# A change to a kernel

A Trainium2 kernel in Tile for eight cores. Each change is traced through the code before it is run; then its result is given, and at the end why.

## The inputs

From the reference program:

~~~python
kernel_name = 'mk_xattn_ffn_d1_seqx_r4_fa5268'
~~~

The reference program's inputs, by name, type and shape, before any split over the cores:

~~~text
x: bfloat16 [16, 512, 256]
ctx_768: bfloat16 [16, 1601, 192]
L0_xattn_Wq: bfloat16 [256, 256]
L0_xattn_Wk: bfloat16 [192, 256]
L0_xattn_Wv: bfloat16 [192, 256]
L0_xattn_Wo: bfloat16 [256, 256]
L0_xattn_bo: bfloat16 [256]
L0_ffn_w_gate: bfloat16 [704, 256]
L0_ffn_w_up: bfloat16 [704, 256]
L0_ffn_w_down: bfloat16 [256, 704]
~~~

## The kernel

This version passes the check below. Lines that stand in the diff are not repeated here, as marked.

~~~python
from concourse import mybir
import concourse.bass as bass
from concourse.masks import make_identity
A = mybir.AluOpType
AF = mybir.ActivationFunctionType
AX = mybir.AxisListType
F32 = mybir.dt.float32
BF = mybir.dt.bfloat16
I32 = mybir.dt.int32
PSUM = bass.MemoryType.PSUM
B = 2
N = 512
M = 1601
NCH = 13
MT = 65
D = 256
C = 192
FF = 704
# ... lines 19 to 52 stand in the diff
        self.ident_f = k.tile([128, 128], F32, name="ident_f")
        self.mhalf = k.tile([128, 4], F32, name="mhalf")
        nc.gpsimd.memset(self.mhalf[:], -0.5)
        make_identity(nc, self.ident_b[:])
        nc.gpsimd.tensor_copy(out=self.ident_f[:], in_=self.ident_b[:])
        self.wz = k.tile([128, 512], BF, name="wz")
        nc.vector.memset(self.wz[:], 0.0)
    def load(self):
        nc, k, ins = self.nc, self.keep, self.ins
        self.xs, self.cs = [], []
        for b in range(B):
            self.xs.append(k.tile([128, 4, D], BF, name=f"xs{b}"))
            self.cs.append(k.tile([128, NCH, C], BF, name=f"cs{b}"))
        self.wq_r = k.tile([128, 2, D], BF, name="wq_r")
        self.wk_r = k.tile([128, 2, D], BF, name="wk_r")
        self.wv = k.tile([128, 2, D], BF, name="wv")
        self.wo = k.tile([128, 2, D], BF, name="wo")
        self.bo = k.tile([128, D], BF, name="bo")
        def ld_x(b, eng):
            eng.dma_start(out=self.xs[b][:], in_=ins["x"][b].rearrange("(t p) d -> p t d", p=128))
        def ld_c(b, eng, eng2):
            src = ins["ctx_768"][b][0:1536].rearrange("(p c) k -> p c k", c=12)
            for i, e in ((0, eng), (1, eng2)):
                e.dma_start(out=self.cs[b][:, 6 * i:6 * i + 6, :], in_=src[:, 6 * i:6 * i + 6, :])
            eng2.dma_start(out=self.cs[b][0:MT, 12, :], in_=ins["ctx_768"][b][1536:M])
        ld_x(0, nc.sync)
        ld_c(0, nc.scalar, nc.sync)
        nc.scalar.dma_start(out=self.wk_r[:, 0, :], in_=ins["L0_xattn_Wk"][0:128])
        nc.scalar.dma_start(out=self.wk_r[64:128, 1, :], in_=ins["L0_xattn_Wk"][128:C])
        nc.sync.dma_start(out=self.wq_r[:], in_=ins["L0_xattn_Wq"][:, :].rearrange("(k p) e -> p k e", p=128))
        nc.scalar.dma_start(out=self.wv[:, 0, :], in_=ins["L0_xattn_Wv"][0:128])
        nc.vector.memset(self.wv[0:64, 1, :], 0.0)
        nc.scalar.dma_start(out=self.wv[64:128, 1, :], in_=ins["L0_xattn_Wv"][128:C])
        ld_x(1, nc.sync)
        ld_c(1, nc.sync, nc.sync)
        nc.sync.dma_start(out=self.wo[:], in_=ins["L0_xattn_Wo"][:, :].rearrange("(k p) e -> p k e", p=128))
        nc.sync.dma_start(out=self.bo[:], in_=ins["L0_xattn_bo"][:].unsqueeze(0).to_broadcast([128, D]))
        self.wg_r = k.tile([128, 6, D], BF, name="wg_r")
        self.wu_r = k.tile([128, 6, D], BF, name="wu_r")
        self.wd_r = k.tile([128, 2, FF], BF, name="wd_r")
        for t, nm in ((self.wg_r, "L0_ffn_w_gate"), (self.wu_r, "L0_ffn_w_up")):
            nc.sync.dma_start(out=t[:, 0:5, :], in_=ins[nm][0:640].rearrange("(i p) k -> p i k", p=128))
            nc.sync.dma_start(out=t[0:64, 5, :], in_=ins[nm][640:FF])
        nc.sync.dma_start(out=self.wd_r[:], in_=ins["L0_ffn_w_down"][:, :].rearrange("(i p) k -> p i k", p=128))
    def pads(self):
        nc, k = self.nc, self.keep
        self.wq = k.tile([128, 2, 16, 32], BF, name="wq")
        self.wk = k.tile([128, 2, 16, 32], BF, name="wk")
        nc.vector.memset(self.wk[:], 0.0)
        nc.vector.memset(self.wq[:], 0.0)
        nc.vector.tensor_copy(out=self.wk[:, 0, :, 0:16], in_=self.wk_r[:, 0, :].rearrange("p (h d) -> p h d", d=16))
        nc.vector.tensor_copy(out=self.wk[64:128, 1, :, 0:16], in_=self.wk_r[64:128, 1, :].rearrange("p (h d) -> p h d", d=16))
        for i in range(2):
            nc.vector.tensor_scalar(out=self.wq[:, i, :, 0:16], in0=self.wq_r[:, i, :].rearrange("p (h d) -> p h d", d=16),
                                    scalar1=0.25, scalar2=None, op0=A.mult)
        self.va = [k.tile([128, NCH, 16, 17], BF, name=f"va{b}") for b in range(B)]
        for b in range(B):
            nc.gpsimd.memset(self.va[b][:, :, :, 16:17], 1.0)
    def ln(self, src, P, T, dst, tag):
        nc, w = self.nc, self.work
        st = w.tile([128, T, 6], F32, name="ln_st" + tag, tag="ln_st" + tag)
# ... lines 114 to 134 stand in the diff
        cT0, cT1 = self.cT[b] = (self.work.tile([128, M], BF, name="cT0", tag="cT0", bufs=1),
                                 self.work.tile([128, M], BF, name="cT1", tag="cT1", bufs=1))
        for part, (dst, w0, pw) in enumerate(((cT0, 0, 128), (cT1, 64, 128))):
            for c0 in range(0, NCH, 8):
                ps = self.ps_m([128, 1024], BF)
# ... lines 140 to 146 stand in the diff
                yield
    def x_T(self, b):
# ... lines 149 to 160 stand in the diff
        nc, k = self.nc, self.keep
        cT0, cT1 = self.cT[b]
        xT = self.xT[b]
        qt = self.qT[b][g] = k.tile([128, N], BF, name=f"qT{b}{g}")
# ... lines 165 to 176 stand in the diff
        nc = self.nc
# ... lines 178 to 184 stand in the diff
        nc = self.nc
        cT0, cT1 = self.cT[b]
        for c0 in range(0, NCH, 2):
            nc2 = min(2, NCH - c0)
            ps = self.ps_m([128, 512], F32)
# ... lines 190 to 197 stand in the diff
            yield
    def phase(self, b, n0, W):
        per = 512 // W
        for sg in range(4 // per):
            pairs = [(sg * per + gl, c) for c in range(NCH) for gl in range(per)]
# ... lines 203 to 213 stand in the diff
                g, c = bk["pairs"][q]
                nc.tensor.matmul(s[:, i * 512 + q * W:i * 512 + (q + 1) * W], lhsT=self.kT[bk["b"]][r, g, c * 128:c * 128 + 128],
                                 rhs=self.qT[bk["b"]][g][r, bk["n0"]:bk["n0"] + W], start=True, stop=True)
        return s
    def exp(self, un, s):
        p = self.pp.tile([128, 1536], BF, name="p", tag="p")
        self.nc.scalar.activation(out=p[:, 0:512 * len(un)], in_=s[:, 0:512 * len(un)], func=AF.Exp)
        return p
    def av(self, un, p):
        nc = self.nc
        done = None
        W = un[0]["W"]
        per = 512 // W
        cut = next((i + 1 for i, bk in enumerate(un) if bk["last"] and bk["j"] == 3), len(un))
        for lo, hi in ((0, cut), (cut, len(un))):
            for q in range(per):
                for i in range(lo, hi):
                    bk = un[i]
                    j, b = bk["j"], bk["b"]
                    g, c = bk["pairs"][q]
                    mm = 128 if c < 12 else MT
                    gl = g % per
                    nc.tensor.matmul(self.o[32 * j:32 * j + 17, gl * W:(gl + 1) * W], lhsT=self.va[b][0:mm, c, 4 * g + j, :],
                                     rhs=p[0:mm, i * 512 + q * W:i * 512 + (q + 1) * W], start=bk["first"] and q == 0, stop=c == NCH - 1,
                                     skip_group_check=True)
            if hi > lo and un[hi - 1]["last"] and un[hi - 1]["j"] == 3:
                done = un[hi - 1]
                self.norm_a(done)
        return done
    def norm_a(self, bk):
        bk["os"] = os = self.work.tile([128, 512], F32, name="os", tag="os")
        self.nc.vector.tensor_copy(out=os[:], in_=self.o[:])
    def norm_b(self, bk):
        nc, w, os = self.nc, self.work, bk["os"]
        b, W, sg = bk["b"], bk["W"], bk["sg"]
        ps = self.ps_m([128, 512], F32)
        for t in range(4):
            nc.tensor.transpose(ps[:, t * 128:(t + 1) * 128], os[:, t * 128:(t + 1) * 128], self.ident_f[:])
        v = ps[:].rearrange("p (t h e) -> p t h e", t=4, h=4)
        rc = w.tile([128, 4, 4], F32, name="rc", tag="rc")
        nc.vector.reciprocal(out=rc[:], in_=v[:, :, :, 16])
        nt = W // 128
        per = 512 // W
        for gl in range(per):
            g = sg * per + gl
            t0 = bk["n0"] // 128
            for tl in range(nt):
                i = gl * nt + tl
                nc.vector.tensor_tensor(out=self.on[b][:, t0 + tl, 64 * g:64 * g + 64].rearrange("p (h d) -> p h d", d=16),
                                        in0=v[:, i, :, 0:16], in1=rc[:, i, :].unsqueeze(2).to_broadcast([128, 4, 16]), op=A.mult)
        yield
    def w_quant(self):
# ... lines 266 to 357 stand in the diff
        nc, tc = self.nc, self.tc
        mine, every = self.mine[b][:, t0:t0 + nt, :], self.every.tile([128, 8, nt * D], BF, name=f"every{b}{t0}")
        with tc.collective(replica_groups=[list(range(8))], shared_outs=[every[:]], sems=1) as cc:
            (recv,) = cc.sems
            cc.remote_dma_broadcast_einops(every[:], mine.rearrange("p t d -> p (t d)"), remote_sem=recv, repeat="R p f -> S p R f")
            cc.wait_inc(recv, 16, acquire=[every[:]])
        ov = self.out[:, :, :].rearrange("(r b) (t p) d -> b p r t d", b=B, p=128)[b]
        ev = every[:].rearrange("p r (t d) -> p r t d", t=nt)
        for r in range(8):
            nc.sync.dma_start(out=ov[:, r, t0:t0 + nt], in_=ev[:, r])
    def drain(self, gen):
        for _ in gen:
            pass
    def main(self):
        nc = self.nc
        stream = []
        for b, n0, W in ((0, 0, 512), (1, 0, 256), (1, 256, 128), (1, 384, 128)):
            stream += list(self.phase(b, n0, W))
        units = []
        while stream:
            nb = 2 if len(units) % 2 else 3
            while any(a["W"] != stream[0]["W"] for a in stream[:nb]):
# ... lines 380 to 437 stand in the diff
            if u:
                av(u - 1)
# ... lines 440 to 464 stand in the diff
        tc = self.tc
        with (
            tc.tile_pool(name="keep", bufs=1) as self.keep,
            tc.tile_pool(name="work", bufs=2) as self.work,
            tc.tile_pool(name="pp", bufs=4) as self.pp,
            tc.tile_pool(name="every", bufs=1) as self.every,
            tc.tile_pool(name="pso", bufs=1, space=PSUM) as self.pso,
            tc.tile_pool(name="psm", bufs=2, space=PSUM) as self.psm,
        ):
# ... lines 474 to 479 stand in the diff
                self.nc.vector.memset(self.kT[b][:, :, 1600:NCH * 128], 0.0)
            self.mine = [k.tile([128, 4, D], BF, name=f"mine{b}") for b in range(B)]
            self.on = [k.tile([128, 4, D], BF, name=f"on{b}") for b in range(B)]
            self.o = self.pso.tile([128, 512], F32, name="o")
            self.load()
            self.consts()
            self.nc.vector.memset(self.o[:], 0.0)
            self.pads()
            self.startup = True
            self.tail = False
            with tc.tile_pool(name="pst", bufs=5, space=PSUM) as self.psm_cur:
                for _ in range(10):
                    ps = self.ps_m([128, 512], F32)
                    self.nc.tensor.matmul(ps[:], lhsT=self.wz[:, 0:128], rhs=self.wz[:], start=True, stop=True)
                self.drain(self.ctx_T(0))
                self.drain(self.x_T(0))
                self.drain(self.qk(0, 0))
                self.drain(self.k_tail(0))
                self.v0 = self.vproj(0)
                next(self.v0)
                next(self.v0)
            self.startup = False
            self.psm_cur = self.psm
            with tc.tile_pool(name="pss", bufs=1, space=PSUM, reuse_waits="tile") as self.pss:
                with tc.manual_schedule(engines={mybir.EngineType.PE, mybir.EngineType.Activation}):
                    done = self.main()
            self.tail = True
            with tc.tile_pool(name="pst2", bufs=5, space=PSUM, reuse_waits="tile") as self.psm_cur:
                self.drain(self.norm_b(done))
                self.drain(self.ffn(1, 3))
                self.gather(1, 2, 2)
def kernel(tc, ins, outs):
    Kern(tc, ins, outs).run()
~~~

## The check

Each version is built for the chip and then run in the instruction-level simulator with its race detector on. The run must end, and the outputs must be finite and agree with the reference within bounds. A version can fail by a data race, a semaphore race, a deadlock, NaN or inf, wrong values, a read of memory that it has not written, or a refusal by the build. The simulator fills memory that was never written with NaN and refuses most reads of bytes that still belong to an earlier tile. Tile gives a tile its slot at its first write; tiles of one tag take their slots in the order in which the code first writes them, while other ready work may be reordered; a deadlock over slots is found when the kernel is built.

## Change 1, to the kernel above

~~~diff
--- before.py
+++ after.py
@@ -19,34 +19,76 @@
 def input_shard_spec():
     core = ("core_a", "core_b", "hbm")
     return {"x": (core, None, None), "ctx_768": (core, None, None)}
+def elems(ap):
+    n = 1
+    for s in ap.shape[1:]:
+        n *= s
+    return n
+class Meter:
+    def __init__(self, eng, cost, key, rate):
+        self.eng, self.cost, self.key, self.rate = eng, cost, key, rate
+    def __getattr__(self, name):
+        fn = getattr(self.eng, name)
+        def call(*args, **kw):
+            out = kw.get("out", args[0] if args else None)
+            aps = [a for a in (out, kw.get("in_"), kw.get("in0"), kw.get("in1")) if hasattr(a, "shape")]
+            self.cost[self.key] += self.rate(name, out, aps)
+            return fn(*args, **kw)
+        return call
+def dve_rate(name, out, aps):
+    n = max(elems(a) for a in aps)
+    bf = all(a.dtype == BF for a in aps)
+    if name == "reciprocal":
+        r = 8.3
+    elif name in ("tensor_copy", "tensor_scalar", "memset"):
+        r = 0.3 if bf else 0.6
+    elif name == "tensor_tensor":
+        r = 0.55 if bf else 1.04
+    else:
+        r = 1.04
+    return 0.09 + n * r * 1e-3
+def pool_rate(name, out, aps):
+    return 0.1 + max(elems(a) for a in aps) * 2.1e-3
+def pe_rate(name, out, aps):
+    return elems(out)
 class Kern:
     def __init__(self, tc, ins, outs):
         self.tc, self.nc, self.ins, self.out = tc, tc.nc, ins, outs[0]
-    def quant(self, src, P, F, dst, pre, pool_tt):
-        nc, w = self.nc, self.work
+        self.cost = dict(dve=0.0, pool=0.0, pe=0, m=0)
+        self.V = Meter(tc.nc.vector, self.cost, "dve", dve_rate)
+        self.G = Meter(tc.nc.gpsimd, self.cost, "pool", pool_rate)
+        self.T = Meter(tc.nc.tensor, self.cost, "pe", pe_rate)
+    def quant(self, src, P, F, dst, pre, pool, sfx=""):
+        w, V, G = self.work, self.V, self.G
         nb = F // 16
         blk = lambda ap: ap.rearrange("p (b k) -> p b k", k=16)
         bc = lambda ap: ap.unsqueeze(2).to_broadcast([P, nb, 16])
-        tt = nc.gpsimd.tensor_tensor if pool_tt else nc.vector.tensor_tensor
-        am = w.tile([P, nb], F32, name="q_am", tag="q_am")
-        sc = w.tile([P, nb], F32, name="q_sc", tag="q_sc")
-        r = w.tile([P, nb], F32, name="q_r", tag="q_r")
-        v = w.tile([P, F], F32, name="q_v", tag="q_v")
-        e = w.tile([P, F], I32, name="q_e", tag="q_e", bufs=1)
-        m = w.tile([P, F], BF, name="q_m", tag="q_m")
-        t = w.tile([P, F], BF, name="q_t", tag="q_t")
-        q = w.tile([P, F], BF, name="q_q", tag="q_q")
-        nc.vector.tensor_reduce(out=am[:], in_=blk(src), axis=AX.X, op=A.max, apply_absolute_value=True)
-        nc.vector.tensor_scalar(out=sc[:], in0=am[:], scalar1=pre / 6.0, scalar2=1e-12, op0=A.mult, op1=A.max)
-        nc.vector.reciprocal(out=r[:], in_=sc[:])
-        nc.vector.tensor_scalar(out=r[:], in0=r[:], scalar1=pre * (1.0 - 2.0 ** -20), scalar2=None, op0=A.mult)
-        tt(out=blk(v[:]), in0=blk(src), in1=bc(r[:]), op=A.mult)
-        nc.vector.tensor_scalar(out=e[:], in0=v[:].bitcast(I32), scalar1=0x7F800000, scalar2=None, op0=A.bitwise_and)
-        nc.vector.tensor_scalar(out=m[:], in0=e[:].bitcast(F32), scalar1=1.0, scalar2=96.0, op0=A.max, op1=A.mult)
-        tt(out=t[:], in0=v[:], in1=m[:], op=A.add)
-        nc.vector.tensor_tensor(out=q[:], in0=t[:], in1=m[:], op=A.subtract)
-        tt = nc.gpsimd.tensor_tensor if pool_tt is True else nc.vector.tensor_tensor
-        tt(out=blk(dst), in0=blk(q[:]), in1=bc(sc[:]), op=A.mult)
+        am = w.tile([P, nb], F32, name="q_am", tag="q_am" + sfx, bufs=1 if sfx else 2)
+        sc = w.tile([P, nb], F32, name="q_sc", tag="q_sc" + sfx, bufs=1 if sfx else 2)
+        r = w.tile([P, nb], F32, name="q_r", tag="q_r" + sfx, bufs=1 if sfx else 2)
+        v = w.tile([P, F], F32, name="q_v", tag="q_v" + sfx, bufs=1 if sfx else 2)
+        e = w.tile([P, F], I32, name="q_e", tag="q_e" + sfx, bufs=1)
+        m = w.tile([P, F], BF, name="q_m", tag="q_m" + sfx, bufs=1 if sfx else 2)
+        t = w.tile([P, F], BF, name="q_t", tag="q_t" + sfx, bufs=1 if sfx else 2)
+        q = w.tile([P, F], BF, name="q_q", tag="q_q" + sfx, bufs=1 if sfx else 2)
+        V.tensor_reduce(out=am[:], in_=blk(src), axis=AX.X, op=A.max, apply_absolute_value=True)
+        V.tensor_scalar(out=sc[:], in0=am[:], scalar1=pre / 6.0, scalar2=1e-12, op0=A.mult, op1=A.max)
+        V.reciprocal(out=r[:], in_=sc[:])
+        V.tensor_scalar(out=r[:], in0=r[:], scalar1=pre * (1.0 - 2.0 ** -20), scalar2=None, op0=A.mult)
+        yield
+        (G if pool > 0 else V).tensor_tensor(out=blk(v[:]), in0=blk(src), in1=bc(r[:]), op=A.mult)
+        if pool > 0:
+            yield
+        V.tensor_scalar(out=e[:], in0=v[:].bitcast(I32), scalar1=0x7F800000, scalar2=None, op0=A.bitwise_and)
+        V.tensor_scalar(out=m[:], in0=e[:].bitcast(F32), scalar1=1.0, scalar2=96.0, op0=A.max, op1=A.mult)
+        yield
+        (G if pool > 1 else V).tensor_tensor(out=t[:], in0=v[:], in1=m[:], op=A.add)
+        if pool > 1:
+            yield
+        V.tensor_tensor(out=q[:], in0=t[:], in1=m[:], op=A.subtract)
+        if pool > 2:
+            yield
+        (G if pool > 2 else V).tensor_tensor(out=blk(dst), in0=blk(q[:]), in1=bc(sc[:]), op=A.mult)
     def consts(self):
         nc, k = self.nc, self.keep
         self.ident_b = k.tile([128, 128], BF, name="ident_b")
@@ -114,21 +156,24 @@
         mv = w.tile([128, T, 2], F32, name="ln_mv" + tag, tag="ln_mv" + tag)
         rs = w.tile([128, T], F32, name="ln_rs" + tag, tag="ln_rs" + tag)
         for t in range(T):
-            nc.vector.bn_stats(out=st[:, t, :], in_=src(t))
+            self.V.bn_stats(out=st[:, t, :], in_=src(t))
         for t in range(T):
-            nc.vector.bn_aggr(out=mv[:, t, :], in_=st[:, t, :])
-        nc.vector.tensor_scalar(out=rs[:], in0=mv[:, :, 1], scalar1=1e-5, scalar2=None, op0=A.add)
-        nc.gpsimd.tensor_tensor(out=rs[:], in0=rs[:], in1=self.mhalf[:, 0:T], op=A.pow)
+            self.V.bn_aggr(out=mv[:, t, :], in_=st[:, t, :])
+        self.V.tensor_scalar(out=rs[:], in0=mv[:, :, 1], scalar1=1e-5, scalar2=None, op0=A.add)
+        yield
+        self.G.tensor_tensor(out=rs[:], in0=rs[:], in1=self.mhalf[:, 0:T], op=A.pow)
+        yield
         for t in range(T):
-            nc.vector.tensor_scalar(out=dst(t), in0=src(t), scalar1=mv[:, t, 0:1], scalar2=rs[:, t:t + 1],
+            self.V.tensor_scalar(out=dst(t), in0=src(t), scalar1=mv[:, t, 0:1], scalar2=rs[:, t:t + 1],
                                     op0=A.subtract, op1=A.mult)
     def evict(self, out, in_):
         self.ev += 1
         if self.ev % 2 and self.startup:
             self.nc.scalar.copy(out=out, in_=in_)
         else:
-            self.nc.vector.tensor_copy(out=out, in_=in_)
+            self.V.tensor_copy(out=out, in_=in_)
     def ps_m(self, shape, dt):
+        self.cost["m"] += 1
         return self.psm_cur.tile(shape, dt, name="pm", tag="m")
     def ctx_T(self, b):
         nc, k = self.nc, self.keep
@@ -140,7 +185,7 @@
                 tot = 0
                 for c in range(c0, min(NCH, c0 + 8)):
                     mm = 128 if c < 12 else MT
-                    nc.tensor.transpose(ps[0:pw, (c - c0) * 128:(c - c0) * 128 + mm], self.cs[b][0:mm, c, w0:w0 + pw],
+                    self.T.transpose(ps[0:pw, (c - c0) * 128:(c - c0) * 128 + mm], self.cs[b][0:mm, c, w0:w0 + pw],
                                         self.ident_b[0:mm, 0:mm])
                     tot += mm
                 self.evict(dst[0:pw, c0 * 128:c0 * 128 + tot], ps[0:pw, 0:tot])
@@ -149,12 +194,12 @@
         nc, w = self.nc, self.work
         xn = w.tile([128, 4, D], BF, name="xn", tag="xn", bufs=1)
         self.xT[b] = w.tile([128, 2, N], BF, name="xT", tag="xT", bufs=1)
-        self.ln(lambda t: self.xs[b][:, t, :], 128, 4, lambda t: xn[:, t, :], "1")
+        yield from self.ln(lambda t: self.xs[b][:, t, :], 128, 4, lambda t: xn[:, t, :], "1")
         yield
         ps = self.ps_m([128, 1024], BF)
         for kk in range(2):
             for t in range(4):
-                nc.tensor.transpose(ps[:, kk * 512 + t * 128:kk * 512 + (t + 1) * 128], xn[:, t, kk * 128:(kk + 1) * 128], self.ident_b[:])
+                self.T.transpose(ps[:, kk * 512 + t * 128:kk * 512 + (t + 1) * 128], xn[:, t, kk * 128:(kk + 1) * 128], self.ident_b[:])
         self.evict(self.xT[b][:].rearrange("p k n -> p (k n)"), ps[:])
         yield
     def qk(self, b, g):
@@ -165,12 +210,12 @@
         for m0 in range(0, 1536, 512):
             ps = self.ps_m([128, 512], F32)
             for i, ct in enumerate((cT0, cT1)):
-                nc.tensor.matmul(ps[:], lhsT=self.wk[:, i, 4 * g:4 * g + 4, :], rhs=ct[:, m0:m0 + 512], start=i == 0, stop=i == 1)
+                self.T.matmul(ps[:], lhsT=self.wk[:, i, 4 * g:4 * g + 4, :], rhs=ct[:, m0:m0 + 512], start=i == 0, stop=i == 1)
             self.evict(self.kT[b][:, g, m0:m0 + 512], ps[:])
             yield
         ps = self.ps_m([128, N], F32)
         for kk in range(2):
-            nc.tensor.matmul(ps[:], lhsT=self.wq[:, kk, 4 * g:4 * g + 4, :], rhs=xT[:, kk, :], start=kk == 0, stop=kk == 1)
+            self.T.matmul(ps[:], lhsT=self.wq[:, kk, 4 * g:4 * g + 4, :], rhs=xT[:, kk, :], start=kk == 0, stop=kk == 1)
         self.evict(qt[:], ps[:])
         yield
     def k_tail(self, b):
@@ -178,7 +223,7 @@
         ps = self.ps_m([128, 512], F32)
         for g in range(4):
             for i, ct in enumerate(self.cT[b]):
-                nc.tensor.matmul(ps[:, g * MT:(g + 1) * MT], lhsT=self.wk[:, i, 4 * g:4 * g + 4, :], rhs=ct[:, 1536:M], start=i == 0, stop=i == 1)
+                self.T.matmul(ps[:, g * MT:(g + 1) * MT], lhsT=self.wk[:, i, 4 * g:4 * g + 4, :], rhs=ct[:, 1536:M], start=i == 0, stop=i == 1)
         self.evict(self.kT[b][:, :, 1536:M], ps[:, 0:4 * MT].rearrange("p (g m) -> p g m", g=4))
         yield
     def vproj(self, b):
@@ -190,8 +235,8 @@
             for c in range(c0, c0 + nc2):
                 mm = 128 if c < 12 else MT
                 o = (c - c0) * D
-                nc.tensor.matmul(ps[0:mm, o:o + D], lhsT=cT0[:, c * 128:c * 128 + mm], rhs=self.wv[:, 0, :], start=True, stop=False)
-                nc.tensor.matmul(ps[0:mm, o:o + D], lhsT=cT1[:, c * 128:c * 128 + mm], rhs=self.wv[:, 1, :], start=False, stop=True)
+                self.T.matmul(ps[0:mm, o:o + D], lhsT=cT0[:, c * 128:c * 128 + mm], rhs=self.wv[:, 0, :], start=True, stop=False)
+                self.T.matmul(ps[0:mm, o:o + D], lhsT=cT1[:, c * 128:c * 128 + mm], rhs=self.wv[:, 1, :], start=False, stop=True)
             mm = 128 if c0 < 12 else MT
             self.evict(self.va[b][0:mm, c0:c0 + nc2, :, 0:16].rearrange("p c h d -> p (c h) d"),
                        ps[0:mm, 0:D * nc2].rearrange("p (h d) -> p h d", d=16))
@@ -203,11 +248,13 @@
             for i in range(NCH):
                 for j in range(4):
                     yield dict(b=b, n0=n0, W=W, j=j, pairs=pairs[i * per:(i + 1) * per], first=i == 0, last=i == NCH - 1, sg=sg)
-    def scores(self, un, u):
+    def scores(self, un, u, warm=0):
         nc = self.nc
         nb = 3 - u % 2
         s = self.pss.tile([128, 512 * nb], F32, name=f"s{nb}", tag=f"s{nb}")
         W = un[0]["W"]
+        for _ in range(warm):
+            nc.tensor.matmul(s[:, 0:512], lhsT=self.wz[:, 0:128], rhs=self.wz[:], start=True, stop=True)
         for q in range(512 // W):
             for i, bk in enumerate(un):
                 r = slice(32 * bk["j"], 32 * bk["j"] + 32)
@@ -266,92 +313,99 @@
         for src in (self.wg_r, self.wu_r):
             for i0, ni, P in ((0, 2, 128), (2, 2, 128), (4, 1, 128), (5, 1, 64)):
                 ap = src[0:P, i0:i0 + ni, :].rearrange("p i k -> p (i k)")
-                self.quant(ap, P, ni * D, ap, 1.0, True)
+                yield from self.quant(ap, P, ni * D, ap, 1.0, 3, "w")
                 yield
         for i in range(2):
-            self.quant(self.wd_r[:, i, :], 128, FF, self.wd_r[:, i, :], 1.0, True)
-            yield
+            for f0 in (0, 352):
+                ap = self.wd_r[:, i, f0:f0 + 352]
+                yield from self.quant(ap, 128, 352, ap, 1.0, 3, "w")
+                yield
+        self.wq_done = True
     def w_T(self):
         nc, k = self.nc, self.keep
         self.wgT = k.tile([128, 2, FF], BF, name="wgT")
         self.wuT = k.tile([128, 2, FF], BF, name="wuT")
         self.wdT = k.tile([128, 6, D], BF, name="wdT")
-        nc.gpsimd.memset(self.wdT[64:128, 5, :], 0.0)
-        self.drain(self.wq_gen)
+        self.G.memset(self.wdT[64:128, 5, :], 0.0)
+        while not self.wq_done:
+            yield "wait"
         for src, dst in ((self.wg_r, self.wgT), (self.wu_r, self.wuT)):
             for kk in range(2):
                 ps = self.ps_m([128, 1024], BF)
                 for i in range(6):
                     P = 128 if i < 5 else 64
-                    nc.tensor.transpose(ps[:, i * 128:i * 128 + P], src[0:P, i, kk * 128:(kk + 1) * 128], self.ident_b[0:P, 0:P])
-                nc.vector.tensor_copy(out=dst[:, kk, :], in_=ps[:, 0:FF])
+                    self.T.transpose(ps[:, i * 128:i * 128 + P], src[0:P, i, kk * 128:(kk + 1) * 128], self.ident_b[0:P, 0:P])
+                self.V.tensor_copy(out=dst[:, kk, :], in_=ps[:, 0:FF])
                 yield
         for c0, nch in ((0, 4), (4, 2)):
             ps = self.ps_m([128, 1024], BF)
             for c in range(c0, c0 + nch):
                 P = 128 if c < 5 else 64
                 for i in range(2):
-                    nc.tensor.transpose(ps[0:P, (c - c0) * 256 + i * 128:(c - c0) * 256 + i * 128 + 128],
+                    self.T.transpose(ps[0:P, (c - c0) * 256 + i * 128:(c - c0) * 256 + i * 128 + 128],
                                         self.wd_r[:, i, c * 128:c * 128 + P], self.ident_b[:])
             nf = 4 if c0 == 0 else 1
-            nc.vector.tensor_copy(out=self.wdT[:, c0:c0 + nf, :].rearrange("p c d -> p (c d)"), in_=ps[:, 0:256 * nf])
+            self.V.tensor_copy(out=self.wdT[:, c0:c0 + nf, :].rearrange("p c d -> p (c d)"), in_=ps[:, 0:256 * nf])
             if c0:
-                nc.vector.tensor_copy(out=self.wdT[0:64, 5, :], in_=ps[0:64, 256:512])
+                self.V.tensor_copy(out=self.wdT[0:64, 5, :], in_=ps[0:64, 256:512])
             yield
+        self.wt_done = True
     def ffn(self, b, t):
         nc, w = self.nc, self.work
         psb = self.ps_m([128, 1024], BF)
         for kk in range(2):
-            nc.tensor.transpose(psb[:, kk * 128:(kk + 1) * 128], self.on[b][:, t, kk * 128:(kk + 1) * 128], self.ident_b[:])
+            self.T.transpose(psb[:, kk * 128:(kk + 1) * 128], self.on[b][:, t, kk * 128:(kk + 1) * 128], self.ident_b[:])
         oT = w.tile([128, 2, 128], BF, name="oT", tag="oT")
-        nc.vector.tensor_copy(out=oT[:].rearrange("p k n -> p (k n)"), in_=psb[:, 0:256])
+        self.V.tensor_copy(out=oT[:].rearrange("p k n -> p (k n)"), in_=psb[:, 0:256])
         xb = w.tile([128, D], F32, name="xb", tag="xb")
-        nc.gpsimd.tensor_tensor(out=xb[:], in0=self.xs[b][:, t, :], in1=self.bo[:], op=A.add)
+        self.G.tensor_tensor(out=xb[:], in0=self.xs[b][:, t, :], in1=self.bo[:], op=A.add)
         yield
         ps = self.ps_m([128, 512], F32)
         for kk in range(2):
-            nc.tensor.matmul(ps[:, 0:D], lhsT=oT[:, kk, :], rhs=self.wo[:, kk, :], start=kk == 0, stop=kk == 1)
+            self.T.matmul(ps[:, 0:D], lhsT=oT[:, kk, :], rhs=self.wo[:, kk, :], start=kk == 0, stop=kk == 1)
         x1 = w.tile([128, D], F32, name="x1", tag="x1")
-        nc.vector.tensor_tensor(out=x1[:], in0=ps[:, 0:D], in1=xb[:], op=A.add)
+        self.V.tensor_tensor(out=x1[:], in0=ps[:, 0:D], in1=xb[:], op=A.add)
         h0 = w.tile([128, D], F32, name="h0", tag="h0")
-        self.ln(lambda _: x1[:], 128, 1, lambda _: h0[:], "2")
+        yield from self.ln(lambda _: x1[:], 128, 1, lambda _: h0[:], "2")
         hq = w.tile([128, D], BF, name="hq", tag="hq")
-        self.quant(h0[:], 128, D, hq[:], 1.0, 0)
+        yield from self.quant(h0[:], 128, D, hq[:], 1.0, 0)
         yield
         psb = self.ps_m([128, 1024], BF)
         for kk in range(2):
-            nc.tensor.transpose(psb[:, kk * 128:(kk + 1) * 128], hq[:, kk * 128:(kk + 1) * 128], self.ident_b[:])
+            self.T.transpose(psb[:, kk * 128:(kk + 1) * 128], hq[:, kk * 128:(kk + 1) * 128], self.ident_b[:])
         hT = w.tile([128, 2, 128], BF, name="hT", tag="hT")
-        nc.vector.tensor_copy(out=hT[:].rearrange("p k n -> p (k n)"), in_=psb[:, 0:256])
-        yield
+        self.V.tensor_copy(out=hT[:].rearrange("p k n -> p (k n)"), in_=psb[:, 0:256])
+        yield
+        while not self.wt_done:
+            yield "wait"
         h2 = w.tile([128, FF], F32, name="h2", tag="h2")
         for f0 in range(0, FF, 256):
             fw = min(256, FF - f0)
             ps = self.ps_m([128, 512], F32)
             for o0, wT in ((0, self.wgT), (256, self.wuT)):
                 for kk in range(2):
-                    nc.tensor.matmul(ps[:, o0:o0 + fw], lhsT=hT[:, kk, :], rhs=wT[:, kk, f0:f0 + fw], start=kk == 0, stop=kk == 1)
+                    self.T.matmul(ps[:, o0:o0 + fw], lhsT=hT[:, kk, :], rhs=wT[:, kk, f0:f0 + fw], start=kk == 0, stop=kk == 1)
             yield "hold"
             th = w.tile([128, 256], F32, name="th", tag="th")
             nc.scalar.activation(out=th[:, 0:fw], in_=ps[:, 0:fw], func=AF.Tanh, scale=0.5)
             w1 = w.tile([128, 256], F32, name="w1", tag="w1")
-            nc.vector.scalar_tensor_tensor(out=w1[:, 0:fw], in0=th[:, 0:fw], scalar=1.0, in1=ps[:, 0:fw], op0=A.add, op1=A.mult)
-            nc.vector.tensor_tensor(out=h2[:, f0:f0 + fw], in0=w1[:, 0:fw], in1=ps[:, 256:256 + fw], op=A.mult)
+            self.V.scalar_tensor_tensor(out=w1[:, 0:fw], in0=th[:, 0:fw], scalar=1.0, in1=ps[:, 0:fw], op0=A.add, op1=A.mult)
+            self.V.tensor_tensor(out=h2[:, f0:f0 + fw], in0=w1[:, 0:fw], in1=ps[:, 256:256 + fw], op=A.mult)
             yield
         gq = w.tile([128, 768], BF, name="gq", tag="gq")
-        nc.gpsimd.memset(gq[:, FF:768], 0.0)
-        self.quant(h2[:], 128, FF, gq[:, 0:FF], 0.5, 0 if self.tail else 2)
+        self.G.memset(gq[:, FF:768], 0.0)
+        yield from self.quant(h2[:], 128, FF, gq[:, 0:FF], 0.5, 0 if self.tail else 2)
         yield
         psb = self.ps_m([128, 1024], BF)
         gT = w.tile([128, 6, 128], BF, name="gT", tag="gT")
         for i in range(6):
-            nc.tensor.transpose(psb[:, i * 128:(i + 1) * 128], gq[:, i * 128:(i + 1) * 128], self.ident_b[:])
-        nc.vector.tensor_copy(out=gT[:].rearrange("p i n -> p (i n)"), in_=psb[:, 0:768])
+            self.T.transpose(psb[:, i * 128:(i + 1) * 128], gq[:, i * 128:(i + 1) * 128], self.ident_b[:])
+        self.V.tensor_copy(out=gT[:].rearrange("p i n -> p (i n)"), in_=psb[:, 0:768])
         yield
         ps = self.ps_m([128, 512], F32)
         for i in range(6):
-            nc.tensor.matmul(ps[:, 0:D], lhsT=gT[:, i, :], rhs=self.wdT[:, i, :], start=i == 0, stop=i == 5)
-        nc.vector.tensor_tensor(out=self.mine[b][:, t, :], in0=ps[:, 0:D], in1=x1[:], op=A.add)
+            self.T.matmul(ps[:, 0:D], lhsT=gT[:, i, :], rhs=self.wdT[:, i, :], start=i == 0, stop=i == 5)
+        self.V.tensor_tensor(out=self.mine[b][:, t, :], in0=ps[:, 0:D], in1=x1[:], op=A.add)
         self.ready.add((b, t))
         yield
     def gather(self, b, t0, nt):
@@ -380,58 +434,98 @@
                 nb -= 1
             units.append(stream[:nb])
             stream = stream[nb:]
-        queue = []
-        state = dict(hold=None, active=[])
+        class Job:
+            def __init__(self, gen):
+                self.gen, self.ready, self.big = gen, 0.0, gen.__name__ == "ffn"
         def chain(*gens):
             for g in gens:
                 yield from g
-        def step():
-            while len(state["active"]) < 2 and queue:
-                state["active"].append(queue.pop(0))
-            if not state["active"]:
-                return "idle"
-            g = state["active"].pop(0)
+        queue, active, held = [], [], []
+        clk = dict(now=0.0, dve=0.0, pool=0.0, mi=0, cols=0)
+        mfree = [0.0, 0.0]
+        cost = self.cost
+        def put(*gens):
+            queue.extend(Job(g) for g in gens)
+        def advance(job):
+            cost.update(dve=0.0, pool=0.0, pe=0, m=0)
             try:
-                r = next(g)
+                r = next(job.gen)
             except StopIteration:
-                return step()
-            if r == "hold":
-                state["hold"] = g
-                return "hold"
-            state["active"].append(g)
+                r = "end"
+            t = clk["now"]
+            if cost["dve"]:
+                t = max(t, clk["dve"])
+            if cost["pool"]:
+                t = max(t, clk["pool"])
+            t += cost["dve"] + cost["pool"]
+            if cost["dve"]:
+                clk["dve"] = t
+            if cost["pool"]:
+                clk["pool"] = t
+            job.ready = t + (0.6 if cost["dve"] or cost["pool"] else 0.0)
+            for _ in range(cost["m"]):
+                mfree[clk["mi"] % 2] = job.ready
+                clk["mi"] += 1
+            clk["cols"] += cost["pe"]
+            return r
+        def step(limit):
+            while queue and (not queue[0].big or sum(j.big for j in active) < 2):
+                active.append(queue.pop(0))
+            for job in list(active):
+                if job in held or job.ready > clk["now"] or mfree[clk["mi"] % 2] > clk["now"]:
+                    continue
+                if clk["dve"] > clk["now"] + limit:
+                    return False
+                active.remove(job)
+                r = advance(job)
+                if r == "hold":
+                    held.append(job)
+                    mfree[(clk["mi"] - 1) % 2] = 1e9
+                    job.mi = (clk["mi"] - 1) % 2
+                if r != "end":
+                    active.append(job)
+                if r != "wait":
+                    return True
+            return False
         def post():
-            g = state["hold"]
-            if g is not None:
-                state["hold"] = None
-                next(g)
-                state["active"].insert(0, g)
-        queue.append(chain(self.v0, *[self.qk(0, g) for g in range(1, 4)], self.x_T(1), self.ctx_T(1),
-                           self.qk(1, 0), self.k_tail(1), *[self.qk(1, g) for g in range(1, 4)], self.vproj(1), self.w_T()))
-        wq = self.wq_gen = self.w_quant()
+            for job in held[:1]:
+                held.remove(job)
+                advance(job)
+                clk["now"] += 0.27
+                mfree[job.mi] = job.ready
+        put(chain(self.v0, *[self.qk(0, g) for g in range(1, 4)], self.x_T(1), self.ctx_T(1),
+                  self.qk(1, 0), self.k_tail(1), *[self.qk(1, g) for g in range(1, 4)], self.vproj(1), self.w_T()))
+        put(self.w_quant())
         nu = len(units)
         ss = {0: self.scores(units[0], 0), 1: self.scores(units[1], 1)}
         ps = {}
+        norms = []
         def av(u):
             done = self.av(units[u], ps.pop(u))
-            if done is None:
-                return None
-            if u == nu - 1:
-                return done
-            state["norm"] = done
+            if done is not None:
+                clk["dve"] = max(clk["dve"], clk["now"]) + 0.6
+                if u < nu - 1:
+                    norms.append(done)
+            return done
         def norm():
-            done = state.pop("norm", None)
-            if done is None:
+            if not norms:
                 return False
+            done = norms.pop()
             self.drain(self.norm_b(done))
+            clk["dve"] = max(clk["dve"], clk["now"]) + 1.5
+            mfree[clk["mi"] % 2] = clk["dve"]
+            clk["mi"] += 1
+            clk["cols"] += 1024
             if done["b"] == 0 and done["sg"] == 3:
-                queue.extend([self.ffn(0, t) for t in range(4)])
-                queue.append(self.gath_gen(0, 0, 4))
+                put(*[self.ffn(0, t) for t in range(4)])
+                put(self.gath_gen(0, 0, 4))
             if done["b"] == 1 and done["n0"] == 0 and done["sg"] == 1:
-                queue.extend([self.ffn(1, 0), self.ffn(1, 1), self.gath_gen(1, 0, 2)])
+                put(self.ffn(1, 0), self.ffn(1, 1), self.gath_gen(1, 0, 2))
             if done["n0"] == 256:
-                queue.append(self.ffn(1, 2))
+                put(self.ffn(1, 2))
             return True
         for u in range(0, nu, 2):
+            clk["now"] += 0.05 + 0.43 * len(units[u])
             ps[u] = self.exp(units[u], ss.pop(u))
             if u + 2 < nu:
                 ss[u + 2] = self.scores(units[u + 2], u + 2)
@@ -440,25 +534,26 @@
             last = av(u)
             post()
             if u + 1 < nu:
+                clk["now"] += 0.05 + 0.43 * len(units[u + 1])
                 ps[u + 1] = self.exp(units[u + 1], ss.pop(u + 1))
             if u + 3 < nu:
-                ss[u + 3] = self.scores(units[u + 3], u + 3)
-            if not norm():
-                if step() != "hold":
-                    step()
-            elif state["hold"] is None:
-                step()
-            if u % 4 == 2:
-                next(wq, None)
+                ss[u + 3] = self.scores(units[u + 3], u + 3, warm=int(clk["cols"] < 700))
+            clk["cols"] = 0
+            near = any(bk["last"] and bk["j"] == 3 for x in units[u + 1:u + 4] for bk in x)
+            norm()
+            for _ in range(4):
+                if clk["cols"] > 1300 or not step(0.0 if near else 1.2):
+                    break
         if last is None:
             last = av(nu - 1)
-        while state["active"] or queue or state["hold"]:
+        while active or queue:
+            clk["now"] += 1.0
             post()
-            step()
+            step(1.0)
         return last
     def gath_gen(self, b, t0, nt):
         while any((b, t) not in self.ready for t in range(t0, t0 + nt)):
-            yield
+            yield "wait"
         self.gather(b, t0, nt)
         yield
     def run(self):
@@ -474,6 +569,7 @@
             k = self.keep
             self.ev = 0
             self.ready = set()
+            self.wq_done = self.wt_done = False
             self.qT, self.cT, self.xT = [{}, {}], {}, {}
             self.kT = [k.tile([128, 4, NCH * 128], BF, name=f"kT{b}") for b in range(B)]
             for b in range(B):
~~~

### Trace

1. The hunks in the diff's order.
   - New `Meter`, `dve_rate`, `pool_rate` and `pe_rate` wrap three engines and add estimated costs to `self.cost`.
   - `quant` becomes a generator. It gains `sfx` tags with one buffer, and `pool` selects which products go to GpSimd.
   - `ln` becomes a generator with two yields. `ps_m` counts tiles of tag `m`.
   - `ctx_T`, `x_T`, `qk`, `k_tail` and `vproj` call through the wrappers.
   - `scores` may put a warm matmul from `wz` into `s[:, 0:512]`.
   - `w_quant` uses tags `q_*w` and halves the down weights. `w_T` and `ffn` yield `"wait"` on flags.
   - `main` paces jobs by an estimated clock: at most four `step` calls for each pair of units, and at most two active `ffn` jobs.
   - `gath_gen` yields `"wait"`, and `run` initialises the flags.

2. Wrapper calls. `out` comes from the keyword or from `args[0]`, and the original call is forwarded unchanged. `__getattr__` is reached only for engine methods. The new GpSimd operands (`v`, `t`, the weight slices) are all in SBUF, so no PSUM operand moves there.

3. Does SBUF still fit?
   - `keep` is 99424 B: xs 4096, cs 9984, four weights 4096, bo 512, wg_r/wu_r 6144, wd_r 2816, padded wq/wk 4096, va 14144, kT 26624, mine/on 8192, qT 8192, wgT/wuT 5632, wdT 3072, constants 1824.
   - `work` was about 58432 B, `pp` is 12288 B and `every` is 32768 B, which makes 202912 B.
   - The new tags take 3·128 + 2048 + 2048 + 3·1024 = 7552 B, giving 210464 B.
   - The Trainium skill's SBUF page gives about 208 KiB usable, which is 212992 B. By this sum it fits, with about 2.5 KB left.
   - PSUM banks are 1+2+5 = 8 in every phase, as before.

4. Can the two `m` slots deadlock with two held `ffn` jobs? A hold marks its slot 1e9, and a second hold marks the other. `post` runs before `norm` in each pair and releases the first held job. `norm_b` then takes that slot, and `mi` points at the slot still held, so `step` stays blocked. Never more than two tiles are live, so this closes.

5. Interleaved `q_*` tags. Each of two `ffn` jobs has at most one `quant` alive, which is two tiles against `bufs=2`. `q_e` is written and last read inside one segment. `w_quant` has its own tags, and its in-place `dst` is written after both reads of `src`. No deadlock appears.

6. The warm matmul writes bank 0 of `s` with `start=True`. The real scores then overwrite all 512 columns, each with `start=True`. `wz` is zeroed at the start. The values are unchanged.

7. `av` now returns `done` for every finished group. Could `last` be set early and skip the final unit?
   - The blocks are 208 + 104 + 104.
   - 208 gives 83 units (41 pairs of 3+2, then one of 3).
   - Unit 83 has 2 blocks, 40 units take 100 and unit 124 takes 2.
   - Unit 125 has 2, units 126 to 165 take 100 and unit 166 takes 2.
   - So `nu` = 167 is odd, and the last trip runs `av(166)` itself. This closes.

8. The first use of each prepared tile depends on how often the first chain is advanced. Within one pair's `step` calls `clk["now"]` does not move. `advance` sets `job.ready = t + 0.6` for any segment with VectorE or GpSimd cost, and `step` skips a job with `job.ready > clk["now"]`. Every chain segment has such a cost: each `vproj`, `qk`, `k_tail` and `ctx_T` segment evicts with `self.V`, and the four of `x_T` are V, G, V, V. So the chain advances at most once per trip of `for u in range(0, nu, 2)`.

9. First trips. At u=0 `now` is 1.34 + 0.91 = 2.25. The chain runs `vproj(0)` c0=4 and becomes ready near 3.25. `w_quant` takes the next step with about 1.20 of VectorE, so `dve` is 3.84. At u=2 `now` is 4.50 and both are ready. The chain gets c0=6, 8, 10, 12 at u=2, 4, 6, 8, then the four segments of `qk(0,1)` at u=10 to 16. Unit 20 (blocks 50 to 52) is the first with g=1. Its scores are issued at u=18, when `qT[0][1]` exists. It is met with no trip to spare.

10. Middle trips. At u=20, 42 and 62 `norm()` sets `clk["dve"]` to at least `now + 1.5`. That exceeds `now + 1.2`, so `step` returns False and the chain gains nothing. Batch 1's scores for unit 83 are issued at u=80 and need `qk(1,0)`, `k_tail(1)` and `qk(1,1)`. That is 5+12+4+4+4+1+4 = 34 segments. Trips u=0 to 78 are 40, less 3 for the norms, so about 37. No key is missing there.

11. Who writes `va[1]` before batch 1's first `av`?
   - The chain places `vproj(1)` after `qk(1,1)` to `qk(1,3)`.
   - The segments before it are 5 (`v0`) + 12 (`qk(0,1..3)`) + 4 (`x_T`) + 4 (`ctx_T`) + 4 (`qk(1,0)`) + 1 (`k_tail`) + 12 = 42.
   - The first write of `self.va[1][..., 0:16]` is therefore segment 43, at the earliest in trip 43, which is u=84.
   - Unit 83 is the first of batch 1 (b=1, c=0), and `av(u - 1)` consumes it in trip u=84. The step loop stands at the end of that trip.
   - Even without the norm trips the write is emitted after the read, and with them it is at least four trips later still.

12. Does something else fill those bytes? `pads` sets only `self.va[b][:, :, :, 16:17]` to 1.0. The matmul takes `lhsT=self.va[b][0:mm, c, 4 * g + j, :]`, all 17 columns. Columns 0 to 15 of chunk 0 have no writer before it. Tile orders accesses by the code's order, so the later `vproj` write becomes a write after the read and cannot supply the value. The old loop took up to two steps per trip with no readiness test; the new gate removes that pace.

13. Weighing. SBUF space, the slots, the warm matmul and the unit count close. The read in `av(83)` is certain on every schedule, since it is fixed while the program is emitted. The expected failure is a read of never-written bytes of `va1`. The same bytes would carry NaN into `o` if the read itself were let through, which makes NaN the second candidate.

Verdict before the run: it reads memory that it has not written, or goes out of bounds (chance of passing: 5 in 100).

### Result

The version read memory that it had not written, or went out of bounds.

~~~text
concourse.bass_interp.WorkerFailure: Worker process crashed during simulation: 1 (exit code 1), 2 (exit code 1), 3 (exit code 1), 4 (exit code 1), 5 (exit code 1), 6 (exit code 1), 7 (exit code 1), 8 (exit code 1)
Worker 1 raised RuntimeError: Attempt to read data for sbuf tensor va1_175 (id: 31) accessed memory that's partially uninitialized
(The other workers' errors are in this exception's `raised`, and on stderr.)
~~~

## Trying a fix

Step 11 found this fault: `va1_175` in the message is `va[1]`, read by `av(83)` before segment 43 writes its columns 0 to 15. The patch sets a floor under the first chain's progress: 49 segments, through `vproj(1)`, by the end of trip u=80.

~~~diff
--- before.py
+++ after.py
@@ -438,4 +438,5 @@
             def __init__(self, gen):
                 self.gen, self.ready, self.big = gen, 0.0, gen.__name__ == "ffn"
+                self.n = 0
         def chain(*gens):
             for g in gens:
@@ -449,4 +450,5 @@
         def advance(job):
             cost.update(dve=0.0, pool=0.0, pe=0, m=0)
+            job.n += 1
             try:
                 r = next(job.gen)
@@ -496,4 +498,5 @@
         put(chain(self.v0, *[self.qk(0, g) for g in range(1, 4)], self.x_T(1), self.ctx_T(1),
                   self.qk(1, 0), self.k_tail(1), *[self.qk(1, g) for g in range(1, 4)], self.vproj(1), self.w_T()))
+        prep = queue[0]
         put(self.w_quant())
         nu = len(units)
@@ -545,4 +548,6 @@
                 if clk["cols"] > 1300 or not step(0.0 if near else 1.2):
                     break
+            while prep.n < min(49, 1 + 3 * u // 5):
+                advance(prep)
         if last is None:
             last = av(nu - 1)
~~~

The floor gives 10 segments after u=16, where `qk(0,1)` needs 9, and 49 after u=80, before the first batch 1 `av`. Forced segments meet no held tile: an `ffn` holds only after `wt_done`, which `w_T` sets later in the same chain. No tile is added, so space is unchanged. The remaining risk is a fault in the later `ffn` or gather pacing, which the crash hid. Chance of passing: 86 in 100.

The patched version passed the check.

The run confirms that floored progress of the chain cures the fault; the patched version was not run on a chip. No hunk is left untested, since counter, handle and floor act together. Given up are the readiness, slot, column and VectorE-backlog tests for chain segments behind the floor. The constants fit this block count only. Moving `vproj(1)` before `qk(1,2)` would not be enough by itself. By the end of u=100 the chain has had 51 trips, of which the four with a norm give it nothing, so it has at most 47 segments. The scores of unit 104, issued at u=102, need `qk(1,3)`, which would then end at segment 49.

## Why change 1 failed

The deciding rule comes from the code and the message: a write emitted after a read cannot feed it, because dependencies follow the order in which the code emits accesses. Before the change the loop stepped the chain up to twice per trip with no readiness test, which kept the writes ahead of their readers. A chip would be harmed too, since the matmul would use stale SBUF bytes (not run).

The trace in hindsight. The forecast was right, and by the true cause. Step 11 decided it, and its counts hold when recounted.

Step 8 is false in "Every chain segment has such a cost". While `wq_done` is false, `w_T` in the same chain yields `"wait"` in segments that, after the first with its `memset`, cost nothing. They come after `vproj(1)`, so the count stands.

Step 2 calls the GpSimd operands `v`, `t` and the weight slices new, but the old `quant` already put the same products on GpSimd. Its conclusion about PSUM holds.

The result settles that the build completed, so the SBUF sum of step 3 and the slots of steps 4 and 5 did not stop it. The pass of the patched version bears out that the crash hid no second fault that the check finds in the later `ffn` and gather pacing.

Step 10 is false in saying that the scores of unit 83 need `k_tail(1)`: that unit reads only chunk 0 of `kT[1]`, and `k_tail` writes columns from 1536 on. It merely stands before `qk(1,1)` in the chain, so the count of 34 segments holds. Step 10's "about 37" was an estimate, and the failure at `va1` rather than at a key tile is consistent with it.

To carry over. When a change gates how often a producer generator is advanced inside a software-scheduled loop, count its segments up to the first write of each tile and compare the trip with the one that emits the first read.
